# A change to a kernel

A Trainium2 kernel in raw Bass. Each change is traced through the code before it is run; then its result is given, and at the end why.

## The inputs

From the reference program:

~~~python
kernel_name = 'mk_seq_preln_d1_jaxref_r8_72e79f'
~~~

The reference program's inputs, by name, type and shape:

~~~text
L0_attn_x: float32 [2, 1024, 128]
L0_attn_W_attn: float32 [128, 384]
L0_attn_b_attn: float32 [384]
L0_attn_W_proj: float32 [128, 128]
L0_attn_b_proj: float32 [128]
L0_ffn_Wg: float32 [8, 128]
L0_ffn_W1: float32 [8, 512, 128]
L0_ffn_b1: float32 [8, 512]
L0_ffn_Wo: float32 [128, 256]
L0_ffn_bo: float32 [128]
~~~

## The kernel

This version passes the check below. Parts that the changes do not touch are left out, as marked.

~~~python
import concourse.bass as bass
from concourse import mybir
from contextlib import ExitStack
F32 = mybir.dt.float32
F32R = mybir.dt.float32r
U32 = mybir.dt.uint32
ALU = mybir.AluOpType
ACT = mybir.ActivationFunctionType
AX = mybir.AxisListType
P = 128
B, T, C = 2, 1024, 128
H, DH = 16, 8
WIN, POOLED, LEVELS = 64, 8, 4
NB = T // WIN
GH = 4
# ... lines 16 to 21 stand in the diff
VC = HR + GH
SR = SLOTS * HR
# ... lines 24 to 27 left out
PAD = WIN
C_IDENT = 0
C_BAND = C_IDENT + P
C_POOLW = C_BAND + WIN
C_DEN = C_POOLW + 1
# ... lines 33 to 44 stand in the diff
        c[j * LK:(j + 1) * LK, C_DEN + j] = weight[:LK]
    c[:, C_IOTA:C_IOTA + E] = np.arange(E)
# ... lines 47 to 50 left out
def weights_by_input(np, inputs):
    def paired(w, bias):
        rows = np.array(w, np.float32)
# ... lines 54 to 56 left out
        return rows, last
    def by_row(w):
# ... lines 59 to 65 stand in the diff
    wg, wg_last = paired(np.asarray(inputs["L0_ffn_Wg"]).T, 0.0)
    wo = np.asarray(inputs["L0_ffn_Wo"]).T.reshape(2, P, C).transpose(1, 0, 2)
# ... lines 68 to 71 left out
    }
GENERAL = {"xT", "qk", "kp", "v", "pv", "guard", "shiftT", "spread", "proj", "x2T", "gatelog", "hidT", "y"}
# ... lines 74 to 89 stand in the diff
    def attend():
        u, k = local.pop(0)
# ... lines 92 to 95 left out
        if k % 4 == 3:
            norms.append(("values", u, k // 4))
# ... lines 98 to 111 stand in the diff
    for i, at in enumerate([1, 1, 2, 3, 4, 6, 7, 9]):
        beside[UNITS - 1].setdefault(at, []).append(("w1", i))
    for u in range(UNITS):
        for i in range(SPU):
# ... lines 116 to 118 left out
            if i >= 2:
                local.append((u, i - 2))
                unmasked.append((u, i - 2))
# ... lines 122 to 145 stand in the diff
        (4, 7): [("apply2", 1, 1)], (5, 2): [("x2T", 1, 0)], (5, 4): [("x2T", 1, 1)], (6, 0): [("gatelog", 1, 0)],
        (6, 1): [("gatelog", 1, 1)], (6, 2): [("gatelog", 1, 2), ("gatelog", 1, 3), ("gate", 1, 0), ("gate", 1, 1)],
# ... lines 148 to 164 left out
P_RING = 5
SIG_RING, TMP_RING = 3, 5
# ... lines 167 to 172 stand in the diff
    with ctx:
        def sb(name, shape, dt=F32):
            return ctx.enter_context(nc.sbuf_tensor(name, shape, dt))
        def sem(name):
            return ctx.enter_context(nc.semaphore(name))
        const = sb("const", [P, C_COLS])
        ident = const[:, C_IDENT:C_IDENT + P]
        band = const[:, C_BAND:C_BAND + WIN]
        xres = sb("xres", [P, B * TT, C])
        xnorm = sb("xnorm", [P, B * TT, C])
        attT = sb("attT", [P, T])
        denom = sb("denom", [P, T])
        wqkv = attT[:, 0:6 * C].rearrange("p (n c) -> p n c", n=2)
# ... lines 186 to 192 stand in the diff
        xT_hi = sb("xT_hi", [P, PAD + T], F32R)
        xT_lo = sb("xT_lo", [P, PAD + T], F32R)
        pool_sum = [sb(f"pool_sum{l}", [P, T // (POOLED << l)]) for l in range(LEVELS)]
        xpool = sb("xpool", [P, NB, LEVELS, POOLED])
        xpool_hi = sb("xpool_hi", [P, NB, LK], F32R)
# ... lines 198 to 207 stand in the diff
        pks = sb("pks", [SR, NB * LK], F32R)
        pkm = [sb(f"pkm{i}", [P, NB, GH, LK], F32R) for i in range(2)]
        vaug = [sb(f"vaug{i}", [P, NB // 2, GH, VC]) for i in range(2)]
# ... lines 211 to 217 stand in the diff
        stats = sb("stats", [P, TT, 6])
        mv = sb("mv", [P, TT, 2])
# ... lines 220 to 230 left out
        x2T = [(xT_hi, xT_lo), (kst[0], kst[1])]
# ... lines 232 to 240 left out
        ring = [work[:, i * HID:(i + 1) * HID] for i in range(SIG_RING + TMP_RING + 4)]
        sig, gtmp = ring[0:SIG_RING], ring[SIG_RING:SIG_RING + TMP_RING]
# ... lines 243 to 248 stand in the diff
        def gen_bank(step):
            return bank[5 + GEN_AT[step] % GEN_BANKS]
        x_in = [sem(f"x_in{b}") for b in range(3)]
# ... lines 252 to 257 stand in the diff
        wqkv_whole, wqkv_high = sem("wqkv_whole"), sem("wqkv_high")
        ones_ready = sem("ones_ready")
        heads_ready = sem("heads_ready")
        wqkv_ready = sem("wqkv_ready")
        gen_full = sem("gen_full")
        gen_hi = sem("gen_hi")
        gen_dve = sem("gen_dve")
# ... lines 265 to 269 left out
        shift_ready = sem("shift_ready")
        qst_in = [sem(f"qst_in{i}") for i in range(2)]
        kst_in = [sem(f"kst_in{i}") for i in range(2)]
        qmk_in = [sem(f"qmk_in{i}") for i in range(2)]
        pv_act = sem("pv_act")
# ... lines 275 to 280 stand in the diff
        gsub_ready, gexp_ready = sem("gsub_ready"), sem("gexp_ready")
        hid_full, sig_done, hid_done, acc_done = (sem(n) for n in ("hid_full", "sig_done", "hid_done", "acc_done"))
        out_sent = [sem(f"out_sent{i}") for i in range(2)]
        dve_step, pool_step = sem("dve_step"), sem("pool_step")
        def wait_gen_done(eng, step):
# ... lines 286 to 310 stand in the diff
            if ("heads", u, j) in HEADS_BY_DVE:
                eng.tensor_scalar(out, src, mine, None, ALU.mult).then_inc(pkm_ready, 1)
# ... lines 313 to 319 stand in the diff
            xv = x_d.rearrange("b (t p) c -> b p t c", p=P)
            sp.dma_start(xres[:, 0:TT // 2, :], xv[0, :, 0:TT // 2, :]).then_inc(x_in[0], 16)
            sp.dma_start(xres[:, TT // 2:TT, :], xv[0, :, TT // 2:TT, :]).then_inc(x_in[1], 16)
            sp.dma_start(const[:, :], const_d).then_inc(const_in, 16)
            sp.dma_start(xres[:, TT:2 * TT, :], xv[1]).then_inc(x_in[2], 16)
            sp.dma_start(wproj[:, :], wproj_d).then_inc(late_in, 16)
            sp.dma_start(bproj_b[:, :], bproj_d.partition_broadcast(P)).then_inc(late_in, 16)
            sp.dma_start(bo_b[:, :], bo_d.partition_broadcast(P)).then_inc(late_in, 16)
            sp.dma_start(woT[:, :, :], wo_d).then_inc(late_in, 16)
            sp.dma_start(wgate[:, :, :], wg_d).then_inc(late_in, 16)
            def move(dst, src):
# ... lines 331 to 413 stand in the diff
            wait_gen_full(sp, ("x2T", 0, 1))
            load_w1(STAGES - 1)
# ... lines 416 to 422 stand in the diff
                sp.dma_start(out_d[t // TT, (t % TT) * P:(t % TT + 1) * P, :], yout[t % 2][:, :]).then_inc(out_sent[t % 2], 16)
            for i in range(2):
                sp.wait_ge(out_sent[i], 16 * B * TT // 2)
        @block.gpsimd
        def _(gp):
            steps = [0]
            def then(ins):
                steps[0] += 1
                ins.then_inc(pool_step, 1)
                gp.wait_ge(pool_step, steps[0])
# ... lines 433 to 485 left out
            for step in SCHEDULE:
# ... lines 487 to 500 left out
                elif step[0] == "hidden" and step[2] > 0 and step[1:] not in LAST_EXPERTS:
                    _, t, e = step
# ... lines 503 to 508 left out
        def _(act):
# ... lines 510 to 515 left out
            def blank_values(i):
                act.activation(vaug[i][:, :, :, :].rearrange("p c j d -> p (c j d)"), zeros[:, 0:1].broadcast_to([P, NB // 2 * GH * VC]),
                               ACT.Copy).then_inc(blank_act, 1)
# ... lines 519 to 523 left out
            sc = lo = hn = 0
            for step in SCHEDULE:
                kind = step[0]
                if kind == "xT":
                    _, b, n = step
                    wait_gen_full(act, step)
                    if b:
                        wait_gen_full(act, ("pv", 0))
                    act.activation(xT_hi[:, PAD + 512 * n:PAD + 512 * (n + 1)], gen_bank(step)[:, :], ACT.Copy).then_inc(gen_hi, 1)
                    if step == ("xT", 0, 1):
                        blank_values(0)
                elif kind == "qk":
# ... lines 536 to 554 stand in the diff
                    if b:
                        act.wait_ge(vaug_ready, UNITS)
# ... lines 557 to 561 left out
                elif kind == "w1":
                    n = step[1]
                    act.wait_ge(w1_whole, n + 1)
                    act.activation(w1T_hi[:, n, :], w1_stage[n % STAGES][:, 0, :], ACT.Copy).then_inc(w1_high, 1)
                elif kind == "x2T":
                    _, b, n = step
                    wait_gen_full(act, step)
                    act.activation(x2T[b][0][:, PAD + 512 * n:PAD + 512 * (n + 1)], gen_bank(step)[:, :], ACT.Copy).then_inc(gen_hi, 1)
# ... lines 570 to 579 stand in the diff
                    act.wait_ge(nmr_ready, 2 * b + n + 1)
                    for i in range(LN_TILES):
# ... lines 582 to 587 left out
                elif kind == "score":
                    _, u, i = step
# ... lines 590 to 595 left out
                    else:
                        if lo >= P_RING:
                            act.wait_ge(out_done, lo - P_RING + 1)
                        act.activation(prob[lo % P_RING][:, :, :, :],
                                       bank[sc % SCORE_BANKS][:, :].rearrange("p (c j q) -> p c j q", c=2, j=GH), ACT.Exp).then_inc(exp_done, 1)
                        lo += 1
# ... lines 602 to 616 stand in the diff
                    act.activation(gexp[:, :, :], gexp[:, :, :], ACT.Exp).then_inc(gexp_ready, 1)
                elif kind == "hidden":
                    act.wait_ge(hid_full, hn + 1)
                    if hn == 0:
                        act.wait_ge(out_done, 8 * UNITS)
# ... lines 622 to 633 left out
        def _(dve):
            steps = [0]
            def then(ins):
                steps[0] += 1
                ins.then_inc(dve_step, 1)
                dve.wait_ge(dve_step, steps[0])
# ... lines 640 to 664 left out
            def weights():
                dve.wait_ge(wqkv_high, 1)
# ... lines 667 to 674 stand in the diff
                    wait_gen_done(dve, ("gatelog", b, 3))
                    for t in range(TT):
                        ins = dve.max(gtop[:, t, :], glog[:, t, :])
                    then(ins)
                    dve.tensor_tensor(gexp[:, :, :], glog[:, :, :], gtop[:, :, 0:1].broadcast_to([P, TT, E]), ALU.subtract).then_inc(gsub_ready, 1)
                if part == 1:
# ... lines 681 to 684 left out
                    for k in range(TOPK):
                        ins = dve.tensor_tensor(gsel[:, k, :, :], gidx_f[:, :, k:k + 1].broadcast_to([P, TT, E]),
# ... lines 687 to 695 left out
                if part == 3:
# ... lines 697 to 700 left out
                    then(dve.tensor_reduce(csum[:, tiles], comb[:, tiles, :], AX.X, ALU.add))
            def blank_keys(i):
# ... lines 703 to 712 stand in the diff
                kind = step[0]
                if kind in GENERAL and kind not in ACT_LAST:
                    bk = gen_bank(step)
# ... lines 716 to 720 left out
                elif kind == "stat":
                    _, b, n = step
# ... lines 723 to 726 left out
                elif kind == "xT":
                    _, b, n = step
# ... lines 729 to 734 left out
                elif kind == "pool":
                    wait_gen_done(dve, ("xT", step[1], 1))
                    for l in range(1, LEVELS):
                        pair = pool_sum[l - 1][:, :].rearrange("p (a two) -> p a two", two=2)
# ... lines 739 to 748 left out
                    dve.tensor_tensor(xpool_lo[:, :, :], xpool[:, :, :, :].rearrange("p c l k -> p c (l k)"),
                                      xpool_hi[:, :, :].bitcast(F32), ALU.subtract).then_inc(pool_ready, 1)
                elif kind == "qk":
                    _, b, t, n = step
                    cols = slice(512 * n, 512 * (n + 1))
# ... lines 754 to 785 stand in the diff
                elif kind == "shiftT":
                    u = step[1]
                    if u:
                        wait_unit_loads(dve, u - 1, SHIFT)
                    dve.tensor_copy(nshiftT[:, :], bk[0:2 * GH * TT, 0:P]).then_inc(gen_dve, 1)
                elif step in HEADS_BY_DVE:
# ... lines 792 to 801 stand in the diff
                    dve.reciprocal(dcomp[:, :], dcomp[:, :]).then_inc(rden_ready, 1)
# ... lines 803 to 809 stand in the diff
                    tiles = slice(b * TT + 4 * n, b * TT + 4 * n + 4)
                    dve.wait_ge(xb_ready, b + 1)
                    dve.tensor_tensor(xres[:, tiles, :], xres[:, tiles, :], bk[:, :].rearrange("p (t c) -> p t c", t=4), ALU.add)\
                       .then_inc(gen_dve, 1)
                elif kind == "stat2":
                    _, b, n = step
                    wait_gen_done(dve, ("proj", b, n))
                    statistics(tiles_of(b, n))
# ... lines 818 to 825 stand in the diff
                    dve.wait_ge(late_in, 80)
                    then(dve.tensor_tensor(wgate[:, 0, :], wgate[:, 0, :], wgate[:, 1, :], ALU.subtract))
                    then(dve.tensor_copy(wgT_hi[:, :], wgate[:, 0, :]))
                    dve.tensor_tensor(wgT_lo[:, :], wgate[:, 0, :], wgT_hi[:, :].bitcast(F32), ALU.subtract).then_inc(wg_ready, 1)
                elif kind == "x2T":
                    _, b, n = step
# ... lines 832 to 838 left out
                elif kind == "hidden":
                    _, t, e = step
                    dve.wait_ge(sig_done, hn + 1)
                    if e == 0:
                        if t >= 2:
                            wait_gen_full(dve, ("hidT", t - 2))
                        dst = gacc[t % 2]
                    else:
# ... lines 847 to 849 left out
                        dst = gtmp[m % TMP_RING]
# ... lines 851 to 853 left out
                elif kind == "y":
# ... lines 855 to 860 left out
                    dve.tensor_tensor(yout[t % 2][:, :], ybias[:, :], bk[:, 0:C], ALU.add).then_inc(gen_dve, 1)
        @block.tensor
        def _(pe):
            def split3(out, lhs, rhs, start=True, stop=True):
                pe.matmul(out, lhs[0], rhs[0], start=start, stop=False)
# ... lines 866 to 874 stand in the diff
                    if n >= GEN_BANKS:
                        wait_gen_done(pe, GEN[n - GEN_BANKS])
                if kind == "xT":
                    _, b, n = step
# ... lines 879 to 884 left out
                elif kind == "qk":
                    _, b, t, n = step
# ... lines 887 to 893 left out
                elif kind == "v":
                    _, b, n = step
                    pe.wait_ge(xt_ready, 2 * b + n + 1)
                    for i in range(4):
                        t = 4 * n + i
                        rows = slice(PAD + t * P, PAD + (t + 1) * P)
# ... lines 900 to 903 left out
                        out = bk[:, i * C:(i + 1) * C]
                        ins = split3(out, tuple(x[:, 4 * i:4 * i + 4, :].rearrange("p c k -> p (c k)") for x in (xpool_hi, xpool_lo)), wv)
# ... lines 906 to 916 stand in the diff
                elif kind == "spread":
                    _, b, n = step
                    pe.wait_ge(rden_in, 16 * (b + 1))
                    ins = pe.matmul(bk[:, :], const[0:H, C_SPREAD:C_SPREAD + C], rden[:, 512 * n:512 * (n + 1)], start=True, stop=True)
                elif kind == "proj":
                    _, b, n = step
# ... lines 923 to 927 left out
                elif kind == "x2T":
                    _, b, n = step
# ... lines 930 to 932 left out
                elif kind == "gatelog":
                    _, b, n = step
                    wait_gen_done(pe, ("x2T", b, 1))
                    pe.wait_ge(wg_ready, 1)
                    for t in (2 * n, 2 * n + 1):
                        rows = slice(PAD + t * P, PAD + (t + 1) * P)
# ... lines 939 to 961 left out
                elif kind == "score":
                    _, u, i = step
# ... lines 964 to 970 left out
                    if i < 2:
                        for k in range(8):
                            c = 8 * i + k
                            ins = pe.matmul(out[:, k * WIN:(k + 1) * WIN], pkm[s][0:SR + 2 * GH, c, :, :].rearrange("p j k -> p (j k)"),
                                            qst[s][0:SR + 2 * GH, c * WIN:(c + 1) * WIN], start=True, stop=True)
# ... lines 976 to 992 stand in the diff
                        pe.wait_ge(norm_done, u - 1)
                    if k == 0 and u % NG == 0:
                        wait_gen_done(pe, ("pv", u // NG))
                    o = [ob[64 * e:64 * e + VC, k * WIN:(k + 1) * WIN] for e in range(2)]
                    for j in range(GH):
                        for e in range(2):
# ... lines 999 to 1005 stand in the diff
                    _, t, e = step
                    b = t // TT
# ... lines 1008 to 1017 left out
                    rows = slice(PAD + (t % TT) * P, PAD + (t % TT + 1) * P)
# ... lines 1019 to 1023 left out
def kernel(**inputs):
# ... lines 1025 to 1029 left out
    for name, a in weights_by_input(np, inputs).items():
        arrays[name] = np.ascontiguousarray(a)
        args.append(nc.dram_tensor(name, arrays[name].shape, mybir.dt.from_np(arrays[name].dtype), kind="ExternalInput").ap())
    args.append(nc.dram_tensor("out", (B, T, C), F32, kind="ExternalOutput").ap())
# ... lines 1034 to 1036 left out
~~~

## The check

Each version is built for the chip and then run in the instruction-level simulator with its race detector on. The run must end, and the outputs must be finite and agree with the reference within bounds. A version can fail by a data race, a semaphore race, a deadlock, NaN or inf, wrong values, a read of memory that it has not written, or a refusal by the build. The simulator fills memory that was never written with NaN and refuses most reads of bytes that still belong to an earlier tile.

## Change 1, to the kernel above

~~~diff
--- before.py
+++ after.py
@@ -16,6 +16,7 @@
 NG = H // GH
 UNITS = B * NG
 LK = LEVELS * POOLED
+GK = GH * (LK - POOLED)
 TT = T // P
 SLOTS = 3
 HR = GH * DH
@@ -33,12 +34,14 @@
 C_IOTA = C_DEN + GH
 C_SPREAD = C_IOTA + E
 C_HEAD = C_SPREAD + P
-C_COLS = C_HEAD + GH
+C_BARRED = C_HEAD + GH
+C_COLS = C_BARRED + WIN
 def shape_constants(np):
     c = np.zeros((P, C_COLS), np.float32)
     c[:, C_IDENT:C_IDENT + P] = np.eye(P)
     key, qry = np.arange(P)[:, None], np.arange(WIN)[None, :]
     c[:, C_BAND:C_BAND + WIN] = np.where((key > qry) & (key <= qry + WIN), np.finfo(np.float32).max, 0.0)
+    c[:, C_BARRED:C_BARRED + WIN] = np.where((key > qry) & (key <= qry + WIN), 0.0, -2.0 ** 127)
     weight = POOLED * 2.0 ** ((np.arange(P) % LK) // POOLED)
     c[:, C_POOLW] = weight
     for j in range(GH):
@@ -59,7 +62,7 @@
         w = np.array(w, np.float32)
         for t in range(2):
             part = w[..., t * C:(t + 1) * C]
-            part[...] = part.reshape(part.shape[:-1] + (NG, GH, DH)).swapaxes(-1, -2).reshape(part.shape).copy()
+            part[...] = part.reshape(part.shape[:-1] + (NG, GH, DH)).swapaxes(-1, -3).reshape(part.shape).copy()
         return w
     wqkv, wqkv_last = paired(by_row(inputs["L0_attn_W_attn"]), by_row(inputs["L0_attn_b_attn"]))
     w1, w1_last = paired(np.asarray(inputs["L0_ffn_W1"]).transpose(2, 0, 1).reshape(C, E * 2 * HID), np.asarray(inputs["L0_ffn_b1"]).reshape(-1))
@@ -74,16 +77,14 @@
 ACT_LAST = {"v", "hidT"}
 ACT_FIRST = {"xT", "qk", "kp", "x2T"}
 LAG = 3
-GUARD_AT = [2, 0, 0, 5, 3, 1, 0]
-HEADS_AT = {(u, (5 if u == NG - 1 else 6) + j): [(u + 2, j)] for u in range(UNITS - 2) if u + 2 != NG for j in range(GH)}
-HEADS_AT.update({(NG - 1, 0): [(NG, 0), (NG, 1)], (NG - 1, 1): [(NG, 2), (NG, 3)]})
+GUARD_AT = [6, 4, 4, 4, 4, 4, 4]
 HEADS_BY_DVE = [("heads", 0, 2), ("heads", 0, 3)]
 SPU = 2 + NB // 2
 def schedule():
     s = [("stat", 0, 0), ("stat", 0, 1), ("apply", 0, 0), ("apply", 0, 1), ("weights",), ("xT", 0, 0), ("xT", 0, 1), ("pool", 0)]
     s += [("qk", 0, 0, 0), ("qk", 0, 0, 1), ("kp", 0), ("qk", 0, 1, 0), ("qk", 0, 1, 1)]
-    s += [*[("heads", 0, j) for j in range(GH)], ("weight columns",), ("v", 0, 0), *[("guard", 0, m) for m in range(4)], ("shift", 0), ("shiftT", 0)]
-    s += [("v", 0, 1), *[("heads", 1, j) for j in range(GH)]]
+    s += [*[("heads", 0, j) for j in range(GH)], ("weight columns",), ("v", 0, 0), *[("guard", 0, m) for m in range(2)], ("shift", 0), ("shiftT", 0)]
+    s += [("v", 0, 1)]
     unmasked, local, norms = [], [], []
     def mask():
         s.append(("mask",) + unmasked.pop(0))
@@ -98,14 +99,13 @@
         if k == NB // 2 - 1:
             norms.append(("norm", u))
     beside = {
-        0: {0: [("pv", 0)], 3: [("stat", 1, 0)], 8: [("stat", 1, 1), ("apply", 1, 0)]},
-        1: {2: [("apply", 1, 1)], 4: [("xT", 1, 0)], 5: [("xT", 1, 1)]},
-        2: {4: [("pool", 1)], 5: [("qk", 1, 0, 0)], 6: [("qk", 1, 0, 1)], 7: [("kp", 1), ("qk", 1, 1, 0), ("qk", 1, 1, 1)]},
+        0: {0: [("pv", 0)], 3: [("stat", 1, 0)], 5: [("stat", 1, 1)], 7: [("apply", 1, 0)], 9: [("apply", 1, 1)]},
+        1: {2: [("xT", 1, 0)], 4: [("xT", 1, 1)], 6: [("pool", 1)], 8: [("qk", 1, 0, 0)], 9: [("qk", 1, 0, 1)]},
+        2: {0: [("kp", 1)], 2: [("qk", 1, 1, 0)], 4: [("qk", 1, 1, 1)], 8: [("pv", 1)]},
         3: {9: [("v", 1, 0)]},
-        4: {0: [("v", 1, 1)], 2: [("norm", NG - 1)], 5: [("rden", 0)], 8: [("spread", 0, 0)],
-            9: [("spread", 0, 1), ("proj", 0, 0), ("proj", 0, 1)]},
-        5: {5: [("stat2", 0, 0)], 8: [("apply2", 0, 0)]},
-        6: {0: [("x2T", 0, 0)], 4: [("stat2", 0, 1)], 7: [("apply2", 0, 1)], 8: [("gate weights",), ("x2T", 0, 1)]},
+        4: {0: [("v", 1, 1)]},
+        5: {1: [("rden", 0)], 5: [("spread", 0, 0)], 6: [("spread", 0, 1), ("proj", 0, 0)], 7: [("proj", 0, 1)], 8: [("stat2", 0, 0)]},
+        6: {0: [("stat2", 0, 1)], 1: [("apply2", 0, 0)], 3: [("apply2", 0, 1)], 4: [("x2T", 0, 0)], 8: [("gate weights",), ("x2T", 0, 1)]},
         7: {0: [("gatelog", 0, 0)], 3: [("gatelog", 0, 1)], 4: [("gatelog", 0, 2)], 5: [("gatelog", 0, 3)],
             6: [("gate", 0, 0), ("gate", 0, 1)], 8: [("gate", 0, 2)]},
     }
@@ -122,24 +122,19 @@
             if len(local) > LAG:
                 attend()
             s += beside.get(u, {}).get(i, [])
-            s += [("heads",) + h for h in HEADS_AT.get((u, i), [])]
             if u + 1 < UNITS:
                 first = GUARD_AT[u]
-                if first <= i < first + 4:
+                if first <= i < first + 2:
                     s.append(("guard", u + 1, i - first))
-                if i == first + 3:
+                if i == first + 1:
                     s.append(("shift", u + 1))
-                if i == first + 4:
+                if i == first + 2:
                     s.append(("shiftT", u + 1))
-        if u % NG == NG - 1:
+        if u == UNITS - 1:
             mask()
             while local:
-                if len(local) == 1 and u == NG - 1:
-                    s.append(("pv", 1))
                 attend()
-            if u == UNITS - 1:
-                s += norms + [("gate", 0, 3)]
-            norms.clear()
+            s += norms + [("gate", 0, 3)]
     beside = {
         (0, 4): [("rden", 1)], (1, 4): [("spread", 1, 0), ("spread", 1, 1)], (3, 1): [("proj", 1, 0)],
         (3, 3): [("stat2", 1, 0)], (3, 5): [("proj", 1, 1)], (4, 2): [("stat2", 1, 1)], (4, 6): [("apply2", 1, 0)],
@@ -167,6 +162,8 @@
 LAST_BY_PE = 2
 LAST_EXPERTS = [(B * TT - 1, e) for e in range(E - LAST_BY_PE, E)]
 STAGES = 3
+BARRED_BY_PE = (2, 5)
+IDLE = {("xT", 0, 0): 14, ("xT", 0, 1): 2, ("kp", 0): 6, ("guard", 0, 0): 12, ("shiftT", 0): 4, ("score", 0, 0): 8}
 LN_TILES = TT // 2
 def build(nc, x_d, wqkv_d, wproj_d, bproj_d, wg_d, w1_d, wo_d, bo_d, const_d, out_d):
     ctx = ExitStack()
@@ -186,7 +183,9 @@
         wqkv_hi = sb("wqkv_hi", [P, 3 * C], F32R)
         wqkv_lo = sb("wqkv_lo", [P, 3 * C], F32R)
         dcomp = sb("dcomp", [P, P])
-        rden = denom[0:H, :]
+        rden, stage = denom[0:H, :], denom[WIN:WIN + VC, :]
+        q_dram, k_dram = ([nc.dram_tensor(f"{n}_rows{b}", (SLOTS * P, T), F32).ap() for b in range(B)] for n in ("q", "k"))
+        p_dram = [nc.dram_tensor(f"p_rows{b}", (SLOTS * P, NB * LK), F32).ap() for b in range(B)]
         wproj = sb("wproj", [P, C])
         bproj_b = sb("bproj_b", [P, C])
         bo_b = sb("bo_b", [P, C])
@@ -198,10 +197,10 @@
         xpool_lo = sb("xpool_lo", [P, NB, LK], F32R)
         arena = sb("arena", [P, 4, T], F32R)
         q_hi, q_lo, k_hi, k_lo = (arena[:, n, :] for n in range(4))
-        kpool_hi = sb("kpool_hi", [P, NB * LK], F32R)
-        kpool_lo = sb("kpool_lo", [P, NB * LK], F32R)
+        kpool = sb("kpool", [P, 2, NB * LK], F32R)
+        kpool_hi, kpool_lo = kpool[:, 0, :], kpool[:, 1, :]
         vwin = sb("vwin", [P, NB, C])
-        vpool = sb("vpool", [P, NB, NG, VC])
+        vpool = [sb(f"vpool{b}", [P, NB, NG, VC]) for b in range(B)]
         qst = [sb(f"qst{i}", [P, T], F32R) for i in range(2)]
         qmk = [sb(f"qmk{i}", [P, GH, T], F32R) for i in range(2)]
         kst = [sb(f"kst{i}", [P, PAD + T], F32R) for i in range(2)]
@@ -211,7 +210,6 @@
         work = sb("work", [P, P_RING * 512 + 2 * NB * WIN])
         prob = [work[:, i * 512:(i + 1) * 512].rearrange("p (c j q) -> p c j q", c=2, j=GH) for i in range(P_RING)]
         probp = [work[:, P_RING * 512 + i * T:P_RING * 512 + (i + 1) * T].rearrange("p (c q) -> p c q", q=WIN) for i in range(2)]
-        lmax = sb("lmax", [P, TT, GH, LEVELS])
         nshift = sb("nshift", [P, GH, TT])
         nshift_parts = sb("nshift_parts", [P, 2, GH, TT], F32R)
         nshiftT = sb("nshiftT", [2 * GH * TT, P], F32R)
@@ -243,6 +241,9 @@
         gacc = ring[SIG_RING + TMP_RING:SIG_RING + TMP_RING + 2]
         hidT = [r.rearrange("p (a q) -> p a q", a=2) for r in ring[SIG_RING + TMP_RING + 2:]]
         ybias = sb("ybias", [P, C])
+        still = sb("still", [P, 512], F32R)
+        ident_r = sb("ident_r", [P, P], F32R)
+        bar = sb("bar", [P, WIN], F32R)[:, :]
         zeros = sb("zeros", [P, 1])
         yout = [sb(f"yout{i}", [P, C]) for i in range(2)]
         bank = [ctx.enter_context(nc.psum_tensor(f"bank{i}", [P, 512], F32)) for i in range(8)]
@@ -252,6 +253,7 @@
         const_in, wqkv_in, late_in = sem("const_in"), sem("wqkv_in"), sem("late_in")
         w1_in = [sem(f"w1_in{i}") for i in range(STAGES)]
         mask_done = sem("mask_done")
+        still_ready, bar_ready = sem("still_ready"), sem("bar_ready")
         xt_ready = sem("xt_ready")
         den_in, rden_ready, rden_in = sem("den_in"), sem("rden_ready"), sem("rden_in")
         zeros_ready, queries_blank, keys_blank, blank_act = sem("zeros_ready"), sem("queries_blank"), sem("keys_blank"), sem("blank_act")
@@ -275,6 +277,9 @@
         pkm_ready = sem("pkm_ready")
         shift_in = [sem(f"shift_in{i}") for i in range(2)]
         pks_in = sem("pks_in")
+        pkm_in = [sem(f"pkm_in{i}") for i in range(2)]
+        q_spilled, k_spilled, p_spilled = ([sem(f"{n}_spilled{b}") for b in range(B)] for n in ("q", "k", "p"))
+        value_in = sem("value_in")
         score_full, exp_done, out_done, norm_done, vaug_ready = (sem(n) for n in ("score_full", "exp_done", "out_done", "norm_done", "vaug_ready"))
         w1_whole, w1_high, w1_ready = sem("w1_whole"), sem("w1_high"), sem("w1_ready")
         wg_ready = sem("wg_ready")
@@ -286,25 +291,31 @@
             kind = step[0] in ACT_LAST
             n = sum((s[0] in ACT_LAST) == kind for s in GEN[:GEN_AT[step] + 1])
             eng.wait_ge(gen_act if kind else gen_dve, n)
+        def barred_by_pe(lo):
+            return lo % (NB // 2) in BARRED_BY_PE
+        def wait_prob(eng, lo):
+            if barred_by_pe(lo):
+                eng.wait_ge(exp_done, lo // (NB // 2) * SPU + 2 + lo % (NB // 2) + 1)
+            else:
+                eng.wait_ge(mask_done, sum(not barred_by_pe(k) for k in range(lo + 1)))
         def wait_gen_full(eng, step):
             eng.wait_ge(gen_full, GEN_AT[step] + 1)
         def wait_gen_hi(eng, step):
             eng.wait_ge(gen_hi, sum(s[0] in ACT_FIRST for s in GEN[:GEN_AT[step] + 1]))
         def wait_unit_loads(eng, u, *sems):
-            for pair, n in sems:
-                eng.wait_ge(pair[u % 2], 16 * n * (u // 2 + 1))
-        def pv_part(eng, bk, ci, j):
+            for pair, first, later in sems:
+                s = u % 2
+                eng.wait_ge(pair[s], 16 * ((first if s == 0 else later) + later * (u // 2)))
+        def pv_part(eng, b, bk, ci, j):
             src = slice(ci * LK, (ci + 1) * LK)
-            out = vpool[j * LK:(j + 1) * LK, ci:NB:4, :, j * DH:(j + 1) * DH]
+            out = vpool[b][j * LK:(j + 1) * LK, ci:NB:4, :, j * DH:(j + 1) * DH]
             val = bk[src, :].rearrange("p (c g x) -> p c g x", c=4, g=NG)[:, :, :, j * DH:(j + 1) * DH]
             weight = const[src, C_POOLW:C_POOLW + 1]
             if ci >= 2:
                 return eng.activation(out, val, ACT.Copy, scale=weight)
             return eng.tensor_scalar(out, val, weight, None, ALU.mult)
         def head_columns(eng, u, j):
-            eng.wait_ge(pks_in, 48 * (u + 1))
-            if u >= 2:
-                eng.wait_ge(score_full, (u - 2) * SPU + 2)
+            eng.wait_ge(pks_in, 48)
             out = pkm[u % 2][0:SR, :, j, :]
             src = pks[:, :].bitcast(F32).rearrange("p (c k) -> p c k", k=LK)
             mine = const[0:SR, C_HEAD + j:C_HEAD + j + 1]
@@ -313,7 +324,7 @@
             else:
                 eng.activation(out, src, ACT.Copy, scale=mine).then_inc(pkm_ready, 1)
         PV_PARTS = [(ci, j) for ci in range(2) for j in range(GH)]
-        QST, KST, QMK, SHIFT = (qst_in, 3), (kst_in, 3), (qmk_in, 4), (shift_in, 2)
+        QST, KST, QMK, SHIFT, PKM = (qst_in, 3, 1), (kst_in, 3, 1), (qmk_in, 4, 4), (shift_in, 2, 2), (pkm_in, 0, 4)
         block = ctx.enter_context(nc.Block())
         @block.sync
         def _(sp):
@@ -331,83 +342,118 @@
                 return sp.dma_start(dst.bitcast(F32), src.bitcast(F32))
             def load_w1(n):
                 sp.dma_start(w1_stage[n % STAGES][:, :, :], w1_d[:, n]).then_inc(w1_in[n % STAGES], 16)
+            def spill(dst, src, loaded):
+                move(dst, src).then_inc(loaded, 16)
+            def spill_queries(b):
+                wait_gen_done(sp, ("qk", b, 0, 1))
+                spill(q_dram[b][0:P, :], q_hi, q_spilled[b])
+                spill(q_dram[b][P:SLOTS * P, :].rearrange("(n p) t -> p n t", n=2), arena[:, 0:2, :], q_spilled[b])
+            def spill_keys(b):
+                wait_gen_done(sp, ("qk", b, 1, 1))
+                spill(k_dram[b][2 * P:SLOTS * P, :], k_hi, k_spilled[b])
+                spill(k_dram[b][0:2 * P, :].rearrange("(n p) t -> p n t", n=2), arena[:, 2:4, :], k_spilled[b])
+            def spill_pooled(b):
+                wait_gen_done(sp, ("kp", b))
+                spill(p_dram[b][2 * P:SLOTS * P, :], kpool_hi, p_spilled[b])
+                spill(p_dram[b][0:2 * P, :].rearrange("(n p) t -> p n t", n=2), kpool[:, :, :], p_spilled[b])
             def load_queries(u):
                 b, g, s = u // NG, u % NG, u % 2
-                rows = slice(g * HR, (g + 1) * HR)
-                wait_gen_done(sp, ("qk", b, 0, 1))
+                if u == 0:
+                    wait_gen_done(sp, ("qk", 0, 0, 1))
+                    for n, src in enumerate((q_hi, q_hi, q_lo)):
+                        move(qst[s][n * HR:(n + 1) * HR, :], src[g:P:NG, :]).then_inc(qst_in[s], 16)
+                    return
+                sp.wait_ge(q_spilled[b], 32)
                 if u >= 2:
                     sp.wait_ge(score_full, (u - 2) * SPU + 2)
-                    wait_unit_loads(sp, u - 2, QMK)
-                for n, src in enumerate((q_hi, q_hi, q_lo)):
-                    move(qst[s][n * HR:(n + 1) * HR, :], src[rows, :]).then_inc(qst_in[s], 16)
+                if u == 2:
+                    wait_unit_loads(sp, 0, QMK)
+                sp.dma_start(qst[s][0:SR, :].bitcast(F32), q_dram[b][g:SLOTS * P:NG, :]).then_inc(qst_in[s], 16)
             def load_pooled(u):
                 b, g, s = u // NG, u % NG, u % 2
-                rows = slice(g * HR, (g + 1) * HR)
-                if u:
-                    sp.wait_ge(pkm_ready, GH * u)
-                wait_gen_done(sp, ("kp", b))
-                for n, src in enumerate((kpool_hi, kpool_lo, kpool_hi)):
-                    move(pks[n * HR:(n + 1) * HR, :], src[rows, :]).then_inc(pks_in, 16)
-            def load_stacks(u):
-                load_queries(u)
-                load_pooled(u)
+                if u == 0:
+                    wait_gen_done(sp, ("kp", 0))
+                    for n, src in enumerate((kpool_hi, kpool_lo, kpool_hi)):
+                        move(pks[n * HR:(n + 1) * HR, :], src[g:P:NG, :]).then_inc(pks_in, 16)
+                    return
+                sp.wait_ge(p_spilled[b], 32)
+                if u == 1:
+                    sp.wait_ge(blank_act, 4)
+                else:
+                    sp.wait_ge(score_full, (u - 2) * SPU + 2)
+                for j in range(GH):
+                    sp.dma_start(pkm[s][j:SR:GH, :, j, :].bitcast(F32),
+                                 p_dram[b][GH * j + g:SLOTS * P:GH * NG, :].rearrange("r (c k) -> r c k", k=LK)).then_inc(pkm_in[s], 16)
             def load_keys(u):
-                g, s = u % NG, u % 2
-                rows = slice(g * HR, (g + 1) * HR)
-                wait_gen_done(sp, ("qk", u // NG, 1, 1))
-                if u >= 2:
+                b, g, s = u // NG, u % NG, u % 2
+                if u < 2:
+                    sp.wait_ge(keys_blank, u + 1)
+                else:
                     sp.wait_ge(score_full, (u - 1) * SPU)
-                else:
-                    sp.wait_ge(keys_blank, u + 1)
-                for n, src in enumerate((k_hi, k_lo, k_hi)):
-                    move(kst[s][n * HR:(n + 1) * HR, PAD:], src[rows, :]).then_inc(kst_in[s], 16)
+                if u == 0:
+                    wait_gen_done(sp, ("qk", 0, 1, 1))
+                    for n, src in enumerate((k_hi, k_lo, k_hi)):
+                        move(kst[s][n * HR:(n + 1) * HR, PAD:], src[g:P:NG, :]).then_inc(kst_in[s], 16)
+                    return
+                sp.wait_ge(k_spilled[b], 32)
+                sp.dma_start(kst[s][0:SR, PAD:].bitcast(F32), k_dram[b][g:SLOTS * P:NG, :]).then_inc(kst_in[s], 16)
             def load_head_queries(u):
-                s = u % 2
-                wait_unit_loads(sp, u, QST)
+                b, g, s = u // NG, u % NG, u % 2
                 if u == 0:
+                    wait_unit_loads(sp, 0, QST)
                     sp.wait_ge(queries_blank, 1)
                 elif u == 1:
                     sp.wait_ge(blank_act, 1)
                 for j in range(GH):
-                    move(qmk[s][j:SR:GH, j, :], qst[s][j:SR:GH, :]).then_inc(qmk_in[s], 16)
-            def load_local(u):
-                load_keys(u)
-                load_head_queries(u)
+                    if u == 0:
+                        move(qmk[s][j:SR:GH, j, :], qst[s][j:SR:GH, :]).then_inc(qmk_in[s], 16)
+                    else:
+                        sp.dma_start(qmk[s][j:SR:GH, j, :].bitcast(F32), q_dram[b][GH * j + g:SLOTS * P:GH * NG, :]).then_inc(qmk_in[s], 16)
             def load_shift(u):
                 s = u % 2
                 wait_gen_done(sp, ("shiftT", u))
                 move(qmk[s][SR:SR + 2, :, :], nshiftT[:, :]).then_inc(shift_in[s], 16)
                 move(qst[s][SR:SR + 2 * GH, :], nshiftT[:, :]).then_inc(shift_in[s], 16)
-            def load_denominators(b):
-                sp.wait_ge(norm_done, NG * (b + 1))
-                for g in range(NG):
-                    sp.dma_start(dcomp[g * HR:(g + 1) * HR, :], denom[g * HR:g * HR + GH, :]).then_inc(den_in, 16)
+            def gather_outputs(u):
+                g = u % NG
+                rows = slice(g * HR, (g + 1) * HR)
+                sp.wait_ge(norm_done, u + 1)
+                if u == NG:
+                    wait_gen_full(sp, ("proj", 0, 1))
+                    sp.wait_ge(rden_in, 16)
+                sp.dma_start(dcomp[rows, :], stage[HR:VC, :]).then_inc(den_in, 16)
+                sp.dma_start(attT[rows, :], stage[0:HR, :]).then_inc(value_in, 16)
             def load_reciprocals(b):
                 sp.wait_ge(rden_ready, b + 1)
                 sp.dma_start(rden, dcomp[:, :]).then_inc(rden_in, 16)
             load_queries(0)
             load_pooled(0)
+            spill_queries(0)
             load_keys(0)
+            spill_pooled(0)
             load_head_queries(0)
+            spill_keys(0)
             load_queries(1)
             for u in range(UNITS):
                 load_shift(u)
                 if u == 0:
                     load_pooled(1)
+                if u + 1 < UNITS:
+                    load_keys(u + 1)
+                    load_head_queries(u + 1)
+                if u >= 2:
+                    gather_outputs(u - 2)
                 if u == NG - 2:
-                    load_local(u + 1)
-                elif u == NG - 1:
-                    load_stacks(u + 1)
-                    load_stacks(u + 2)
-                    load_local(u + 1)
-                elif u + 1 < UNITS:
-                    if u == NG:
-                        load_denominators(0)
-                    if u + 2 < UNITS:
-                        load_stacks(u + 2)
-                    if u == NG:
-                        load_reciprocals(0)
-                    load_local(u + 1)
+                    spill_queries(1)
+                    spill_pooled(1)
+                    spill_keys(1)
+                if u == NG:
+                    gather_outputs(NG - 1)
+                elif u == NG + 1:
+                    load_reciprocals(0)
+                if u + 2 < UNITS:
+                    load_queries(u + 2)
+                    load_pooled(u + 2)
                 if u + 2 == UNITS:
                     for i in range(STAGES - 1):
                         load_w1(i)
@@ -416,7 +462,8 @@
             for n in range(STAGES, E):
                 sp.wait_ge(w1_ready, n - STAGES + 1)
                 load_w1(n)
-            load_denominators(1)
+            gather_outputs(UNITS - 2)
+            gather_outputs(UNITS - 1)
             load_reciprocals(1)
             for t in range(B * TT):
                 wait_gen_done(sp, ("y", t))
@@ -536,19 +583,22 @@
                     _, b, t, n = step
                     wait_gen_full(act, step)
                     if b:
-                        wait_unit_loads(act, NG - 1, QST, KST)
-                        wait_unit_loads(act, NG - 2, QST, KST)
+                        act.wait_ge((q_spilled, k_spilled)[t][0], 32)
+                        wait_unit_loads(act, 0, (QST, KST)[t])
                     act.activation(arena[:, 2 * t, 512 * n:512 * (n + 1)], gen_bank(step)[:, :], ACT.Copy,
                                    scale=(QSCALE, 1.0)[t]).then_inc(gen_hi, 1)
                 elif kind == "kp":
                     b = step[1]
                     wait_gen_full(act, step)
                     if b:
-                        act.wait_ge(pks_in, 48 * NG)
-                    act.activation(kpool_hi[:, :], gen_bank(step)[:, :], ACT.Copy).then_inc(gen_hi, 1)
+                        act.wait_ge(p_spilled[0], 32)
+                        act.wait_ge(pks_in, 48)
+                    act.activation(kpool_hi, gen_bank(step)[:, :], ACT.Copy).then_inc(gen_hi, 1)
                     if b == 0:
+                        blank_values(1)
                         shift_heads(1)
-                        blank_values(1)
+                        act.activation(pkm[1][0:SR, :, :, :].rearrange("p c j k -> p (c j k)"), zeros[0:SR, 0:1].broadcast_to([SR, NB * GH * LK]),
+                                       ACT.Copy).then_inc(blank_act, 1)
                 elif kind == "v":
                     _, b, n = step
                     wait_gen_full(act, step)
@@ -570,10 +620,8 @@
                 elif kind == "pv":
                     b = step[1]
                     wait_gen_full(act, step)
-                    if b:
-                        act.wait_ge(out_done, 8 * NG)
                     for ci, j in PV_PARTS:
-                        ins = pv_part(act, gen_bank(step), ci + 2, j)
+                        ins = pv_part(act, b, gen_bank(step), ci + 2, j)
                     ins.then_inc(pv_act, 1)
                 elif kind == "apply2":
                     _, b, n = step
@@ -602,15 +650,14 @@
                     sc += 1
                 elif kind == "norm":
                     u = step[1]
-                    ob, g = bank[3 + u % 2], u % NG
+                    ob = bank[3 + u % 2]
                     act.wait_ge(out_done, 8 * (u + 1))
-                    if u == NG:
-                        wait_gen_full(act, ("proj", 0, 1))
-                    by_parity = [x[:, :].rearrange("p (k e q) -> p k e q", e=2, q=WIN) for x in (attT, denom)]
+                    if u:
+                        act.wait_ge(den_in, 16 * u)
+                        act.wait_ge(value_in, 16 * u)
                     for e in range(2):
-                        blocks = ob[:, :].rearrange("p (k q) -> p k q", q=WIN)
-                        act.activation(by_parity[0][g * HR:(g + 1) * HR, :, e, :], blocks[64 * e:64 * e + HR], ACT.Copy)
-                        ins = act.activation(by_parity[1][g * HR:g * HR + GH, :, e, :], blocks[64 * e + HR:64 * e + VC], ACT.Copy)
+                        ins = act.activation(stage[:, :].rearrange("p (k e q) -> p k e q", e=2, q=WIN)[:, :, e, :],
+                                             ob[64 * e:64 * e + VC, :].rearrange("p (k q) -> p k q", q=WIN), ACT.Copy)
                     ins.then_inc(norm_done, 1)
                 elif kind == "gate" and step[2] == 0:
                     act.wait_ge(gsub_ready, step[1] + 1)
@@ -667,8 +714,14 @@
                 dve.tensor_tensor(wqkv_lo[:, :], wqkv[:, 0, :], wqkv_hi[:, :].bitcast(F32), ALU.subtract).then_inc(wqkv_ready, 1)
             def weight_columns():
                 blank_keys(1)
-                then(dve.tensor_copy(vpool[:, :, :, HR:VC].rearrange("p c g d -> p (c g) d"),
-                                     const[:, C_DEN:C_DEN + GH].unsqueeze(1).broadcast_to([P, NB * NG, GH])))
+                dve.tensor_copy(ident_r[:, :], ident)
+                dve.tensor_copy(bar, const[:, C_BARRED:C_BARRED + WIN]).then_inc(bar_ready, 1)
+                for b in range(B):
+                    if b:
+                        dve.memset(vpool[b][:, :, :, 0:HR].rearrange("p c g d -> p (c g) d"), 0.0)
+                    ins = dve.tensor_copy(vpool[b][:, :, :, HR:VC].rearrange("p c g d -> p (c g) d"),
+                                          const[:, C_DEN:C_DEN + GH].unsqueeze(1).broadcast_to([P, NB * NG, GH]))
+                then(ins)
             def gate(b, part):
                 tiles = slice(b * TT, (b + 1) * TT)
                 if part == 0:
@@ -703,10 +756,11 @@
                 dve.memset(kst[i][0:SR, 0:PAD].bitcast(F32), 0.0)
                 dve.memset(kst[i][SR:SR + 2, :].bitcast(F32), 1.0).then_inc(keys_blank, 1)
             dve.memset(zeros[:, :], 0.0).then_inc(zeros_ready, 1)
+            dve.memset(still[:, :].bitcast(F32), 0.0).then_inc(still_ready, 1)
             blank_keys(0)
             dve.memset(xT_hi[:, 0:PAD].bitcast(F32), 0.0)
             dve.memset(xT_lo[:, 0:PAD].bitcast(F32), 0.0)
-            dve.memset(vpool[:, :, :, 0:HR].rearrange("p c g d -> p (c g) d"), 0.0)
+            dve.memset(vpool[0][:, :, :, 0:HR].rearrange("p c g d -> p (c g) d"), 0.0)
             then(dve.memset(xpool[:, :, :, :], 0.0))
             hn = lo = 0
             for step in SCHEDULE:
@@ -754,32 +808,23 @@
                     dve.scalar_tensor_tensor(arena[:, 2 * t + 1, cols], bk[:, :], (QSCALE, 1.0)[t],
                                              arena[:, 2 * t, cols].bitcast(F32), ALU.mult, ALU.subtract).then_inc(gen_dve, 1)
                 elif kind == "kp":
-                    dve.tensor_tensor(kpool_lo[:, :], bk[:, :], kpool_hi[:, :].bitcast(F32), ALU.subtract).then_inc(gen_dve, 1)
+                    dve.tensor_tensor(kpool_lo, bk[:, :], kpool_hi.bitcast(F32), ALU.subtract).then_inc(gen_dve, 1)
                 elif kind == "pv":
                     b = step[1]
-                    if b:
-                        dve.wait_ge(out_done, 8 * NG)
                     for ci, j in PV_PARTS[:-1]:
-                        pv_part(dve, bk, ci, j)
+                        pv_part(dve, b, bk, ci, j)
                     dve.wait_ge(pv_act, b + 1)
-                    pv_part(dve, bk, *PV_PARTS[-1]).then_inc(gen_dve, 1)
+                    pv_part(dve, b, bk, *PV_PARTS[-1]).then_inc(gen_dve, 1)
                 elif kind == "guard":
                     _, u, m = step
                     if u and m == 0:
                         dve.wait_ge(shift_ready, u)
-                    sc = bk[:, :].rearrange("p (i c j l k) -> p i c j l k", i=2, c=2, l=LEVELS, k=POOLED)
-                    for i in range(2):
-                        mx = lmax[:, 2 * m + i, :, :]
-                        dve.tensor_reduce(mx[:, :, 1:LEVELS], sc[:, i, 0, :, 1:LEVELS, :], AX.X, ALU.max)
-                    mx = lmax[:, 2 * m:2 * m + 2, :, 0]
-                    dve.tensor_reduce(mx[0:WIN, :, :], sc[0:WIN, :, 0, :, 0, :], AX.X, ALU.max)
-                    dve.tensor_reduce(mx[WIN:P, :, :], sc[WIN:P, :, 1, :, 0, :], AX.X, ALU.max).then_inc(gen_dve, 1)
+                        wait_gen_full(dve, ("shiftT", u - 1))
+                    dve.tensor_reduce(nshift[:, :, :].rearrange("p j i -> p i j")[:, 4 * m:4 * m + 4, :],
+                                      bk[:, 0:4 * GK].rearrange("p (i j k) -> p i j k", i=4, j=GH), AX.X, ALU.max, negate=True).then_inc(gen_dve, 1)
                 elif kind == "shift":
                     u = step[1]
-                    wait_gen_done(dve, ("guard", u, 3))
-                    if u:
-                        wait_gen_full(dve, ("shiftT", u - 1))
-                    then(dve.tensor_reduce(nshift[:, :, :].rearrange("p j i -> p i j"), lmax[:, :, :, :], AX.X, ALU.min, negate=True))
+                    wait_gen_done(dve, ("guard", u, 1))
                     then(dve.tensor_copy(nshift_parts[:, 0, :, :], nshift[:, :, :]))
                     dve.tensor_tensor(nshift_parts[:, 1, :, :], nshift[:, :, :], nshift_parts[:, 0, :, :].bitcast(F32), ALU.subtract)\
                        .then_inc(shift_ready, 1)
@@ -792,10 +837,10 @@
                     head_columns(dve, *step[1:])
                 elif kind == "mask":
                     _, u, k = step
-                    dve.wait_ge(exp_done, u * SPU + 2 + k + 1)
-                    dve.tensor_tensor(prob[lo % P_RING][:, :, :, :].rearrange("p c j q -> p (c j) q"),
-                                      prob[lo % P_RING][:, :, :, :].rearrange("p c j q -> p (c j) q"),
-                                      band.unsqueeze(1).broadcast_to([P, 2 * GH, WIN]), ALU.min).then_inc(mask_done, 1)
+                    if not barred_by_pe(lo):
+                        dve.wait_ge(exp_done, u * SPU + 2 + k + 1)
+                        tile = prob[lo % P_RING][:, :, :, :].rearrange("p c j q -> p (c j) q")
+                        dve.tensor_tensor(tile, tile, band.unsqueeze(1).broadcast_to([P, 2 * GH, WIN]), ALU.min).then_inc(mask_done, 1)
                     lo += 1
                 elif kind == "rden":
                     dve.wait_ge(den_in, 16 * NG * (step[1] + 1))
@@ -803,7 +848,7 @@
                 elif kind == "spread":
                     _, b, h = step
                     cols = slice(512 * h, 512 * (h + 1))
-                    dve.wait_ge(norm_done, NG * (b + 1))
+                    dve.wait_ge(value_in, 16 * NG * (b + 1))
                     dve.tensor_tensor(attT[:, cols], attT[:, cols], bk[:, :], ALU.mult).then_inc(gen_dve, 1)
                 elif kind == "proj":
                     _, b, n = step
@@ -818,8 +863,8 @@
                 elif kind == "w1":
                     n = step[1]
                     if n == 0:
-                        wait_unit_loads(dve, UNITS - 1, QST, KST)
-                        wait_unit_loads(dve, UNITS - 2, QST, KST)
+                        dve.wait_ge(q_spilled[1], 32)
+                        dve.wait_ge(k_spilled[1], 32)
                     dve.wait_ge(w1_high, n + 1)
                     dve.tensor_tensor(w1T_lo[:, n, :], w1_stage[n % STAGES][:, 0, :], w1T_hi[:, n, :].bitcast(F32), ALU.subtract).then_inc(w1_ready, 1)
                 elif kind == "gate weights":
@@ -866,9 +911,12 @@
                 pe.matmul(out, lhs[0], rhs[1], start=False, stop=False)
                 return pe.matmul(out, lhs[1], rhs[0], start=False, stop=stop)
             wq, wk, wv = (tuple(w[:, t * C:(t + 1) * C] for w in (wqkv_hi, wqkv_lo)) for t in range(3))
+            pe.wait_ge(still_ready, 1)
             sc = lo = hn = 0
             for step in SCHEDULE:
                 kind = step[0]
+                for _ in range(IDLE.get(step, 0)):
+                    pe.matmul(bank[3][:, :], still[:, 0:P], still[:, :], start=True, stop=True)
                 if kind in GENERAL:
                     bk = gen_bank(step)
                     n = GEN_AT[step]
@@ -906,11 +954,14 @@
                 elif kind == "guard":
                     _, u, m = step
                     wait_unit_loads(pe, u, QST)
-                    pe.wait_ge(pkm_ready, GH * (u + 1))
-                    for i in range(2):
-                        t = 2 * m + i
-                        ins = pe.matmul(bk[:, i * 256:(i + 1) * 256], qst[u % 2][0:SR, t * P:(t + 1) * P],
-                                        pkm[u % 2][0:SR, 2 * t:2 * t + 2, :, :].rearrange("p c j k -> p (c j k)"), start=True, stop=True)
+                    if u == 0:
+                        pe.wait_ge(pkm_ready, GH)
+                    else:
+                        wait_unit_loads(pe, u, PKM)
+                    for i in range(4):
+                        t = 4 * m + i
+                        ins = pe.matmul(bk[:, i * GK:(i + 1) * GK], qst[u % 2][0:SR, t * P:(t + 1) * P],
+                                        pkm[u % 2][0:SR, 2 * t, :, POOLED:LK], start=True, stop=True)
                 elif kind == "shiftT":
                     pe.wait_ge(shift_ready, step[1] + 1)
                     ins = pe.transpose(bk[0:2 * GH * TT, 0:P], nshift_parts[:, :, :, :].bitcast(F32).rearrange("p n j i -> p (n j i)"), ident)
@@ -976,17 +1027,22 @@
                     else:
                         if i == 2:
                             wait_unit_loads(pe, u, KST, QMK)
+                        barred = barred_by_pe(i - 2)
+                        if barred:
+                            if u == 0:
+                                pe.wait_ge(bar_ready, 1)
+                            pe.matmul(out[:, :], ident_r[:, :], bar.unsqueeze(1).broadcast_to([P, 2 * GH, WIN]), start=True, stop=False)
                         for k in range(2):
                             c = 2 * (i - 2) + k
                             ins = pe.matmul(out[:, k * 256:(k + 1) * 256], kst[s][0:SR + 2, c * WIN:c * WIN + P],
-                                            qmk[s][0:SR + 2, :, c * WIN:(c + 1) * WIN], start=True, stop=True)
+                                            qmk[s][0:SR + 2, :, c * WIN:(c + 1) * WIN], start=not barred, stop=(k == 1 or not barred))
                     ins.then_inc(score_full, 1)
                     sc += 1
                 elif kind == "out":
                     _, u, k = step
                     hu = 2 * u + k // 4
                     ob = bank[3 + u % 2]
-                    pe.wait_ge(mask_done, lo + 1)
+                    wait_prob(pe, lo)
                     if k % 4 == 0:
                         pe.wait_ge(vaug_ready, hu + 1)
                     if k == 0 and u >= 2:
@@ -999,7 +1055,7 @@
                             pe.matmul(o[e], vaug[hu % 2][:, (2 * k + e) % 8, j, :], prob[lo % P_RING][:, e, j, :], start=(j == 0), stop=False)
                     for e in range(2):
                         c = 2 * k + e
-                        ins = pe.matmul(o[e], vpool[:, c, u % NG, :], probp[u % 2][:, c, :], start=False, stop=True)
+                        ins = pe.matmul(o[e], vpool[u // NG][:, c, u % NG, :], probp[u % 2][:, c, :], start=False, stop=True)
                     ins.then_inc(out_done, 1)
                     lo += 1
                 elif kind == "hidden":
~~~

### Trace

**Step 1. The hunks in order.**
- Constants: `GK` = 4·24 = 96, `C_BARRED` adds 64 columns holding 0 or -2^127.
- `by_row` swaps axes -1 and -3: q/k row order becomes (d, j, g).
- Schedule: two guards per unit, `heads` only for unit 0, `beside` moved, drain only after unit 7.
- `IDLE` matmuls on `bank[3]`; `BARRED_BY_PE` = (2, 5).
- `stage` = `denom[64:100]`; DRAM `q_dram`, `k_dram`, `p_dram`; `kpool` joined; `vpool` per batch; `lmax` gone; `still`, `ident_r`, `bar` new.
- Semaphores `still_ready`, `bar_ready`, `pkm_in`, the spills and `value_in`.
- Helpers `wait_prob`, `wait_unit_loads` (first/later), `pv_part`, `head_columns`.
- SP: spills, loads from DRAM, `gather_outputs` in place of `load_denominators`, new loop.
- ACT: waits for qk/kp, blanking of `pkm[1]`, norm into `stage`.
- DVE: guard, shift, mask, spread, w1 waits, weight columns.
- PE: idle matmuls, guard, barred scores, `out` via `wait_prob` and `vpool[u // NG]`.

**Step 2. Row order.** Does `g:P:NG` pick unit g? The row is 16d + 4j + g. Stepping by 4 from g gives 32 rows at stack index 4d + j, so head j sits at `j:SR:GH`. In DRAM, slot n adds 128, and stack row 32n + 4d + j lies at 128n + 16d + 4j + g. That is `GH * j + g` with step 16: 24 rows on both sides. Slots: q is hi, hi, lo; k and p are hi, lo, hi, through the `2 * P` slice and the pair at 0:2P. They match the unit 0 moves.

**Step 3. Load counts.** `QST` = (qst_in, 3, 1): u=0 waits 48, u=1 waits 16, u=2 waits 64, u=6 waits 96. Issued on slot 0: 3, then 1 each for u=2, 4, 6. `PKM` = (0, 4): u=1 waits 64, u=2 waits 64, u=7 waits 256; four DMAs each. The spills raise 32, and every reader waits 32. These totals agree.

**Step 4. Reuse of arena and stacks.** For b=1, ACT writes arena after `q_spilled`/`k_spilled` reach 32 and after unit 0's own moves. DVE's low parts follow `gen_hi`. `kpool_hi` waits for `p_spilled[0]` and `pks_in` 48. `pkm[s]` is rewritten after `score_full` (u-2)·10+2, which follows the guard and pooled-score reads. `qst[0]` for u=2 also waits for unit 0's `QMK` moves that read it. `load_pooled(1)` waits `blank_act` 4; the increment of `pkm[1]` is printed, but some earlier ones stand in left-out lines, so that number cannot be fully confirmed.

**Step 5. Guard and barred scores.** The four guard outputs fill 384 columns, within one bank of 512. DVE reduces [128, 4, 4, 24] to [128, 4, 4], i.e. tiles 4m to 4m+3. The shift cancels in softmax. The barred score opens the full bank with `start=True`, and the two later matmuls use `start=False`. By the Trainium skill's page on PSUM, one clearing matmul over the bank followed by non-clearing ones accumulates element by element, so the 512 columns sum properly. `bar_ready` is waited for in unit 0. For lo=2, `wait_prob` gives `exp_done` 0+2+2+1 = 5, the fifth exponent, if each score raises it once. For lo=3 it gives `mask_done` 3, since of k=0..3 only k=2 is barred. Idle matmuls write `bank[3]` on the same engine before unit 0's first `out`, and their input is covered by `still_ready`.

**Step 6. Norm and gather.** `stage` is one buffer shared by all units. Norm u waits `den_in` and `value_in` at 16·u, which presumes exactly one gather per unit, in order. Does SP issue exactly one each? The loop by hand:
- u=0, 1: none.
- u=2: `gather_outputs(0)`, giving `den_in` 16.
- u=3: `gather_outputs(1)`, giving 32.
- u=4: `gather_outputs(2)`, giving 48, then `if u == NG: gather_outputs(NG - 1)`, unit 3, giving 64.
- u=5: `if u >= 2: gather_outputs(u - 2)` runs again with 3, giving 80. Then `load_reciprocals(0)`.
- u=6: unit 4, giving 96. u=7: unit 5, giving 112.
- After the loop: units 6 and 7, giving 144.

Nine gathers stand against eight units. No printed condition excludes u = NG + 1, and the `elif` guards only the reciprocal load.

**Step 7. What orders the second gather of unit 3?** Before it, SP waits for `shiftT` 5, `score_full` 50 in `load_keys(6)`, and `norm_done` 4. Norm 4 on ACT waits `out_done` 40, `den_in` 64 and `value_in` 64. The first gather of unit 3 already supplies both 64s. So norm 4's own waits on `den_in` and `value_in` do not cover the repeated DMAs, which read `stage[HR:VC, :]` and `stage[0:HR, :]`.

The same DMA writes `dcomp[96:128]`. DVE's `rden` waits only `den_in` 16·4 = 64, then runs `reciprocal` in place on all of `dcomp`. That read and write is unordered with the repeated DMA.

**Step 8. Later units.** Norm 5 waits 80, which the repeat supplies, not unit 4's gather (raising it to 96). So norm 5 can overwrite `stage` while unit 4 is still to be gathered, which itself must wait for `proj` 0,1. `rden` for b=1 waits 128, reached when unit 6 lands, before unit 7's. These are further races with wrong values behind them.

**Step 9. Can a hang come earlier?** `gather_outputs(0)` at u=2 comes after `score_full` 20 and norm 0; norm 1 needs only that gather. The spills for b=1 need `qk` 1,1,1 at unit 2, i=4, ahead of guard 3, whose loads were issued in SP's loop 1. Guard 4 in unit 3 needs the loads issued after the spills. Where norms are popped is in left-out lines, but norm 3 needs only gather 2, which precedes gather 3 on SP. No cycle appears up to u=5.

**Step 10. Legality.** Norm reads PSUM partitions 0:36 or 64:100 and writes SBUF 64:100, a ScalarE access the skill allows. `stage` does not overlap `rden` (0:16). DMA touches only SBUF and DRAM. Nothing printed points to a refused build.

**Step 11. Weighing.** The fault met first should be the repeated gather at u=5: likely unordered with norm 4 on `stage` and with the reciprocal on `dcomp`. It is independent of timing for a detector that follows semaphore order. Wrong values and miscounted semaphores would follow from the same line and rank behind it. The forecast is a data race.

Verdict before the run: it fails with a data race (chance of passing: 4 in 100).

### Result

The version failed with a data race.

~~~text
RaceCondition: Single-core race (core 0)
WRITE(dcomp) without proper synchronization with prior op WRITE(dcomp) that updates den_in to 64, but this WRITE only waited on den_in >= 48. Both are SDMA packets (numbered per (queue, engine) ring, over the whole run, in the order their producers registered them): prior is packets on HWDGE queue of SP (qSPDynamicHW) engines 0,1,2,3 (#100 on engine 0); current is packets on HWDGE queue of SP (qSPDynamicHW) engines 0,1,2,3 (#114 on engine 0): same ring (engine 0), but no packet from #100 up to (not including) #114 carries DMB or WB, and a bit on the later packet itself orders nothing before it [cut]
Prior Instruction I-204 :  SP DMACopy wait:S[norm_done]>=4 out=[dt.float32@dcomp_set+12288:[[128, 32], [1, 1], [1, 128]]] in=[dt.float32@denom_set+98304:[[1024, 4], [128, 8], [1, 128]]] queue=qSPDynamicHW mode=Copy oob_is_err=True cce_op=AluOpType.bypass single_packet=False ant_dge_precooked=False  update:S[den_in]+=16
Current Instruction I-226 :  SP DMACopy wait:S[norm_done]>=4 out=[dt.float32@dcomp_set+12288:[[128, 32], [1, 1], [1, 128]]] in=[dt.float32@denom_set+98304:[[1024, 4], [128, 8], [1, 128]]] queue=qSPDynamicHW mode=Copy oob_is_err=True cce_op=AluOpType.bypass single_packet=False ant_dge_precooked=False  update:S[den_in]+=16
~~~

## Trying a fix

Step 6 found it: I-204 and I-226 are the first and repeated `dcomp` DMAs of `gather_outputs(3)`, each waiting `norm_done` 4, writing offset 12288 (32 partitions). I-204 raises `den_in` to 64; I-226 inherits only 48. The message is cut. The loop must skip u = 5.

~~~diff
--- before.py
+++ after.py
@@ -442,5 +442,5 @@
                     load_keys(u + 1)
                     load_head_queries(u + 1)
-                if u >= 2:
+                if u >= 2 and u != NG + 1:
                     gather_outputs(u - 2)
                 if u == NG - 2:
~~~

Each unit is now gathered once: 0 at u=2, 1 at 3, 2 and 3 at 4, 4 at 6, 5 at 7, then 6 and 7. `den_in` and `value_in` reach 64 and 128, so norms, `rden` and `spread` wait for the right gathers. Unit 4's gather also waits for `rden_in` and `proj`. No cycle appears in the printed order. The remaining risk is a fault behind this one, perhaps in left-out lines. Chance of passing: 88 in 100.

The patched version passed the check.

The run confirms that dropping the repeat at u = 5 cures the fault; the patched version was not run on a chip. The patch adds no wait and gives up no part of the change, because `gather_outputs(NG - 1)` at u = 4 still serves unit 3. No printed line holds another repeated gather. The run also gives no sign of the fault in left-out lines that the forecast kept open.

## Why change 1 failed

Two writes to the same bytes by DMAs of one queue need a wait between them: on one ring a write after an earlier write is not ordered. The Trainium skill's page on DMA agrees: when a later descriptor on the same engine and queue completes, an earlier one has finished reading but not necessarily writing, so the later DMA has to wait for the earlier one's completion semaphore.

Before the change, `load_denominators` was called once per batch and gave each unit of that batch its own rows of `dcomp`, so no unit was gathered twice.

A chip can be harmed (not run). The two copies alone would write equal bytes if `stage` held still. But the repeat may put raw values over `dcomp`. The surplus 16 also lets norm 5 pass before unit 4 is gathered.

The trace in hindsight. The forecast of a data race was right. Step 6 decided it, by running the SP loop by hand and counting the gathers.

Step 11 is false on the pair met first. It ranked first the repeat "unordered with norm 4 on `stage` and with the reciprocal on `dcomp`". The message names two DMA writes, a pair that step 7 did not test although step 6 had listed both gathers. The races of steps 7 and 8 follow from the same repeat. No run reports them, and the patched version lacks the repeat.

Step 4 (`blank_act` 4) and step 9 (where norms are popped) rested on left-out lines. The patched version's pass bears them out in the simulator, along with the row order, load counts and barred scores of steps 2, 3 and 5.

To carry over. When a loop with a lag gets an extra early call for one unit, list every call by index and check that each unit is served exactly once. Where a DMA is repeated, test it against its own first copy as well as against other engines.
